# A change to a kernel

A Trainium2 kernel in raw Bass. Each change is traced through the code before it is run; then its result is given, and at the end why.

## The inputs

From the reference program:

~~~python
kernel_name = 'mk_gnn_resnorm_d2_gnn_r32_c5f608'
~~~

The reference program's inputs, by name, type and shape:

~~~text
x: float32 [10000, 512]
src: int32 [5000]
dst: int32 [5000]
edge_attr_512: float32 [5000, 512]
L0_gnn_W: float32 [512, 512]
L0_gnn_b: float32 [512]
L1_gnn_Wq: float32 [512, 512]
L1_gnn_bq: float32 [512]
L1_gnn_Wr: float32 [512, 1536]
L1_gnn_br: float32 [512]
L1_gnn_Wk: float32 [512, 512]
L1_gnn_bk: float32 [512]
L1_gnn_Wv: float32 [512, 512]
L1_gnn_bv: float32 [512]
L1_gnn_Wo: float32 [512, 512]
L1_gnn_bo: float32 [512]
L1_gnn_gamma: float32 [512]
L1_gnn_beta: float32 [512]
~~~

## The kernel

This version passes the check below. Parts that the changes do not touch are left out, as marked.

~~~python
from contextlib import ExitStack
import concourse.bass as bass
from concourse import mybir
F32 = mybir.dt.float32
F32R = mybir.dt.float32r
BF16 = mybir.dt.bfloat16
I32 = mybir.dt.int32
ALU = mybir.AluOpType
ACT = mybir.ActivationFunctionType
AX = mybir.AxisListType
P = 128
N = 10000
E = 5000
D = 512
H = 8
K = D // P
NT = -(-N // P)
# ... lines 18 to 20 left out
BE = 2 * P
NB = EP // BE
# ... lines 23 to 27 left out
WR_EDGE, W0, WR_SRC, WR_DST, WQ, WK, WV, WO = range(8)
# ... lines 29 to 32 left out
HOMES = 12
def wait(eng, sem, count):
    if isinstance(count, int) and count <= 0:
        return
    eng.wait_ge(sem, count)
# ... lines 38 to 49 left out
    for first, last in zip(bounds, bounds[1:]):
# ... lines 51 to 55 left out
def load_x1(nc, g, i):
    n = min(4, NT - 4 * i)
    to = g.x1_homes[i % HOMES][:, 0:n * D].rearrange("p (t d) -> p t d", t=n)
    nc.sync.dma_start(to, g.x1_table[4 * i * P:(4 * i + n) * P, :].rearrange("(t p) d -> p t d", p=P)).then_inc((g.node_in + g.x1_out)[i % HOMES], 16)
class Shared:
    pass
def gnn_kernel(nc, x, dst_in, src_in, eid_in, ea, weights, br, bv, rows, out):
# ... lines 63 to 74 left out
    g.x1_table = dram("x1_table", [NP, D], F32)
    g.coef_table = dram("coef_table", [NB, H, 2 * BE], F32)
    g.msg_table = dram("msg_table", [EP + P, D], F32)
    with ExitStack() as whole:
# ... lines 79 to 84 left out
        g.ps = banks(whole, "ps")
# ... lines 86 to 88 left out
        g.node_in = [sem(f"node_rows_in{s}") for s in range(8)]
# ... lines 90 to 125 left out
        g.over_hi = sb(whole, "rows_over_w_hi", [P, NW, K * D])
        g.over_lo = sb(whole, "rows_over_w_lo", [P, NW, K * D])
# ... lines 128 to 130 left out
        g.ones = sb(whole, "ones", [P, P])
        g.eps = sb(whole, "eps", [P, 1])
# ... lines 133 to 145 left out
        def w(half, slot, k, lo=0, n=D):
            return half[:, slot, k * D + lo:k * D + lo + n]
        def product(pe, to, left, right, first, last, onto=False):
# ... lines 149 to 151 left out
        g.acc_x = sb(whole, "acc_x", [P, D])
        g.acc_xx = sb(whole, "acc_xx", [P, D])
        g.sum_y = sb(whole, "sum_y", [P, D])
        g.sum_xx = sb(whole, "sum_xx", [P, D])
        g.sb, g.sem, g.banks, g.w, g.product = sb, sem, banks, w, product
        g.w_half, g.load_half = w_half, load_half
        with ExitStack() as front:
# ... lines 159 to 166 left out
            node = node_stage(nc, g)
# ... lines 168 to 200 left out
def prologue_stage(nc, g):
    sb, sem = g.sb, g.sem
    R = 4
# ... lines 204 to 206 left out
    with ExitStack() as ctx:
# ... lines 208 to 224 left out
        ps = g.ps
# ... lines 226 to 238 left out
        x_in = g.x_in = [sem(f"x_rows_and_dinv_in{s}") for s in range(R)]
# ... lines 240 to 261 left out
    def sync_program(sp):
# ... lines 263 to 276 left out
        for to, of in ((g.sdst, g.dst_in), (g.ssrc, g.src_in), (g.seid, g.eid_in)):
# ... lines 278 to 282 left out
        for i, (of, o) in enumerate(((g.sdst, 0), (g.ssrc, 0), (g.seid, 0), (g.sdst, 1))):
# ... lines 284 to 359 left out
    def scalar_program(act):
# ... lines 361 to 423 left out
        for j in range(NB + 1):
            one, two = first_and_second(j)
            next_one, next_two = first_and_second(j + 1)
            if j == NB:
                first, second, third, fourth = ahead(j)
# ... lines 429 to 453 left out
    def gpsimd_program(pool):
        def rows_of(table, to, t, i):
# ... lines 456 to 503 left out
    def tensor_program(pe):
# ... lines 505 to 509 left out
        def edge_part(t):
# ... lines 511 to 514 left out
            for k in range(K):
# ... lines 516 to 518 left out
                mm = g.product(pe, ps_r[t % 2][:], [h[:, t % R, k, :] for h in (ea_hi, ea_lo)],
# ... lines 520 to 542 left out
        for t in range(ET):
            mm = pe.matmul(ps_back[0][:, 0:NT], ix.hot_low[:, t, :], ix.hot_high[:, t, :], start=t == 0, stop=t == ET - 1)
# ... lines 545 to 562 left out
        for j in range(NB + 1):
            one, two = first_and_second(j)
            next_one, next_two = first_and_second(j + 1)
            if j == NB:
                first, second, third, fourth = ahead(j)
# ... lines 568 to 723 left out
def node_stage(nc, g):
    sb, sem = g.sb, g.sem
    with ExitStack() as ctx:
        RX = 8
        RS = 4
        RY = 4
# ... lines 730 to 735 left out
        x1 = sb(ctx, "node_x1", [P, RY, D])
        stats = sb(ctx, "node_stats", [P, RY, 6])
        mv = sb(ctx, "node_mv", [P, RY, 4])
        root = sb(ctx, "node_root", [P, RY, 1])
        ps = g.ps
        ps_t, ps_o = ps[0:2], ps[4:8]
# ... lines 742 to 751 left out
        x_in, rn_in = g.node_in, g.sum_in
# ... lines 753 to 761 left out
    def sync_program(sp):
        def load_later(i):
            g.load_half(sp, g.w_half(g.over_lo, i + EARLY), i + EARLY).then_inc(later_in, 16)
        def step(j, s, on):
            if isinstance(j, int) and j == 11:
                load_later(0)
            if s == 0 and not (isinstance(j, int) and (j < FIRST_PIECE or j + 8 >= AFTER_PIECES)):
                sp.wait_ge(later_in, (j - FIRST_PIECE) * 2 + 16)
                load_later((j - FIRST_PIECE) // 8 + 1)
            if on(0) and not (isinstance(j, int) and j < RX):
                wait(sp, y_ok, j - RX + 1)
                sp.dma_start(xr[:, s, :], g.x[bass.ds(j * P, P), :]).then_inc(x_in[s], 16)
            if on(10):
                q = (s - 10) % RY
                sp.wait_ge(x1_ok, j - 9)
                sp.dma_start(g.x1_table[bass.ds((j - 10) * P, P), :], x1[:, q, :]).then_inc(x1_out[q], 16)
        sweep(sp, NT, 10, 8, 16, step)
        sp.wait_ge(b_in, 64)
        for s in range(RY):
            sp.wait_ge(x1_out[s], 16 * ((NT - 1 - s) // RY + 1))
# ... lines 782 to 794 left out
        for acc in (g.acc_x, g.acc_xx, g.sum_y, g.sum_xx):
# ... lines 796 to 877 left out
    def tensor_program(pe):
# ... lines 879 to 883 left out
        def step(j, s, on):
            if on(5):
                q = (s - 5) % 2
                to = ps_o[(s - 5) % 4][:]
                pe.wait_ge(lo_ok, j - 4)
                pe.wait_ge(seed_ok, j - 4)
                for k in range(K):
                    mm = g.product(pe, to, [h[:, q, k, :] for h in (g_hi, g_lo)],
# ... lines 892 to 903 left out
    return sync_program, scalar_program, gpsimd_program, tensor_program, vector_program
def edge_stage(nc, g):
    sb, sem = g.sb, g.sem
    SN = 4
    with ExitStack() as ctx:
# ... lines 909 to 911 left out
        again = sb(ctx, "dst_rows_again", [P, 2, D])
        vt = sb(ctx, "v_turned", [P, 2, K, BE])
        both = sb(ctx, "dst_rows_and_msg", [P, 2, D])
        k_rows = sb(ctx, "k_rows", [P, 2, D])
        expo = sb(ctx, "expo", [H, 2, BE])
        total = sb(ctx, "total", [H, 2, BE + 1])
# ... lines 918 to 925 left out
        node = sb(ctx, "node_rows", [P, SN, D])
        bq_row = sb(ctx, "bq_row", [P, D])
        bk_row = g.bk_row
        ps = g.ps
        ps_r, ps_qk, ps_t, ps_o = ps[0:2], ps[2:4], ps[4:6], ps[6:8]
        def scores(b):
            bank = ps_t[1] if isinstance(b, int) and b == NB - 1 else ps_o[1]
            return bank[0:H, 0:BE]
        xt = [h[:, W0, :].rearrange("p (o k e) -> p o k e", o=2, k=K) for h in (g.w_hi, g.w_lo)]
# ... lines 935 to 948 left out
        q_mm, q_ok, k_mm, k_ok = sem("q_product"), sem("q_rows_ok"), sem("k_product"), sem("k_rows_ok")
        v_mm, v_ok = sem("v_product"), sem("v_ok")
        qk_ok, score_ok, a_t = sem("qk_multiplied"), sem("score_ok"), sem("score_turned")
        gap_ok, exp_ok, cp_ok = sem("gaps_ok"), sem("exp_ok"), sem("coef_ok")
        cp_out, coef_in = sem("coef_stored"), sem("coef_in")
        mul_ok, scan_ok, s_hi, s_lo = sem("v_weighted"), sem("v_summed"), sem("sum_high"), sem("sum_low")
        o_mm, u_ok, m_added, uu_ok, uu_added, xx_ok, xx_added = (sem(n) for n in (
            "o_product", "dst_rows_and_msg_ok", "msg_added", "sums_squared", "sum_squares_added", "dst_rows_squared", "dst_squares_added"))
# ... lines 957 to 963 stand in the diff
        mine = sem("edge_vector_step")
        MINE = 5
        coef_wide = sem("coef_wide")
        Z = NB - 1
        pick = part[0:H, 0, 0, :].rearrange("h (k p) -> h k p", k=K)
        wide = ps_t + ps_r
        late = [again, rows[:, :, 0, :], rows[:, :, 1, :]]
# ... lines 971 to 976 stand in the diff
            return LAST if isinstance(i, int) and i == NT - 1 else P
    def sync_program(sp):
        sp.dma_start(bq_row[:], g.rows[1:2, :].to_broadcast([P, D])).then_inc(const_in, 16)
        def step(j, s, on):
            if on(4):
                for q in range(2):
                    sp.wait_ge(u_ok, 2 * (j - 4) + q + 1)
                    sp.dma_start(g.msg_table[bass.ds((j - 4) * BE + q * P, P), :], both[:, q, :]).then_inc(u_out[q], 16)
# ... lines 985 to 990 left out
            if on(2):
# ... lines 992 to 996 left out
                for half in range(2):
                    of = c.rearrange("(k two) n -> two k n", two=2)[half:half + 1, :, :]
                    sp.dma_start(coef[half * 64:(half + 1) * 64, :, :, :].rearrange("p k c e -> p k (c e)"),
                                 of.to_broadcast([64, K, 2 * BE])).then_inc(coef_in, 16)
            if on(1):
                wait(sp, sq_added, SN * (j - 1))
                for q in range(SN):
                    i = (j - 1) * SN + q
                    if isinstance(i, int) and i >= NT:
                        continue
                    sp.dma_start(node[:, q, :], g.x1_table[bass.ds(i * P, P), :]).then_inc(node_in, 16)
        sweep(sp, NB, 4, 2, 6, step, tail=False)
        def store_u(b):
            for q in range(2):
                sp.wait_ge(u_ok, 2 * b + q + 1)
                sp.dma_start(g.msg_table[b * BE + q * P:b * BE + (q + 1) * P, :], late_u[max(b - Z + 2, 0)][:, q, :]).then_inc(u_out[q], 16)
        store_u(Z - 3)
        sp.wait_ge(r_mm, 2 * NB)
        for i in range(4):
            load_x1(nc, g, i)
        sp.wait_ge(scan_ok, K * (Z - 1))
# ... lines 1018 to 1034 stand in the diff
            sp.wait_ge(u_out[q], 16 * NB)
    def gpsimd_program(pool):
        def gather(j, s, q):
            t = 2 * j + q
            first = isinstance(j, int) and j < 2
            if not (isinstance(j, int) and j == 0):
                if q == 0 and not first:
                    pool.wait_ge(part_in[(s - 1) % 2], 2 * landed(j, s, 1, 2))
                pool.wait_ge(turned, 4 * (j - 1) + 3 + q)
            if not first:
                nc.gpsimd.tensor_copy(idx[:, q, :], g.edge_idx[:, bass.ds(t, 1), 0:3].rearrange("p t c -> p (t c)")).then_inc(idx_ok, 1)
                wait_alone(pool, idx_ok, t - 3, g.passed)
            for o in range(2):
                at = g.edge_idx[:, t, 1 + o:2 + o] if first else idx[:, q, 1 + o:2 + o]
                nc.gpsimd.indirect_dma_start(out=rows[:, q, o, :], out_offset=None, in_=g.x1_table,
                                             in_offset=bass.IndirectOffsetOnAxis(ap=at, axis=0)).then_inc(rows_in[q], 16)
        def gather_part(j, s, q):
            first = isinstance(j, int) and j < 2
            if q == 0 and not first:
                wait_alone(pool, r_turned, 2 * (j - 1), g.passed)
            at = g.edge_idx[:, 2 * j + q, 0:1] if first else idx[:, q, 0:1]
            nc.gpsimd.indirect_dma_start(out=part[:, s, q, :], out_offset=None, in_=g.edge_part,
                                         in_offset=bass.IndirectOffsetOnAxis(ap=at, axis=0)).then_inc(part_in[s], 16)
        for r, out in enumerate(g.x1_out):
# ... lines 1059 to 1063 left out
        nc.gpsimd.memset(total[:, :, 0:1], 0.0).then_inc(init_ok, 1)
        def weigh(b):
            for q in range(2):
                pool.wait_ge(k_ok, 2 * b + q + 1)
                nc.gpsimd.tensor_tensor(k_rows[:, q, :], k_rows[:, q, :], q_rows[:, q, :], ALU.mult).then_inc(qk_ok, 1)
        def step(j, s, on):
# ... lines 1070 to 1075 left out
            if on(2):
                weigh(j - 2)
                pool.wait_ge(node_in, 16 * nodes_up_to(j - 2))
                for q in range(SN):
                    i = (j - 2) * SN + q
                    wait(pool, x_added, i)
                    r = slice(0, n_nodes(i))
                    nc.gpsimd.tensor_tensor(g.acc_x[r, :], g.acc_x[r, :], node[r, q, :], ALU.add).then_inc(x_added, 1)
            if on(4):
                for q in range(2):
                    t = 2 * (j - 4) + q
                    pool.wait_ge(xx_ok, t + 1)
                    wait(pool, xx_added, t)
                    nc.gpsimd.tensor_tensor(g.sum_xx[:], g.sum_xx[:], again[:, q, :], ALU.add).then_inc(xx_added, 1)
            if on(3):
                for q in range(2):
                    t = 2 * (j - 3) + q
                    wait(pool, xx_added, t - 1)
                    nc.gpsimd.tensor_copy(idx2[:, q, :], g.edge_idx[:, bass.ds(t, 1), 2]).then_inc(again_idx, 1)
                    wait_alone(pool, again_idx, t + 1, g.passed)
                    nc.gpsimd.indirect_dma_start(out=again[:, q, :], out_offset=None, in_=g.x1_table,
                                                 in_offset=bass.IndirectOffsetOnAxis(ap=idx2[:, q, :], axis=0)).then_inc(again_in[q], 16)
        sweep(pool, NB, 4, 2, 6, step, tail=False)
        def add_nodes(b):
            pool.wait_ge(node_in, 16 * nodes_up_to(b))
            for i in range(SN * b, nodes_up_to(b)):
                pool.wait_ge(x_added, i)
                n = slice(0, n_nodes(i))
                nc.gpsimd.tensor_tensor(g.acc_x[n, :], g.acc_x[n, :], node[n, i - SN * b, :], ALU.add).then_inc(x_added, 1)
        def take_node_squares(b, dst_squares):
            for i in range(SN * b, nodes_up_to(b)):
                pool.wait_ge(sq_ok, i + 1)
                pool.wait_ge(sq_added, i)
# ... lines 1109 to 1124 stand in the diff
                if i == 0:
                    pool.wait_ge(xx_added, t - 1)
                elif i == 1:
                    pool.wait_ge(turned, 4 * NB)
                nc.gpsimd.indirect_dma_start(out=late[i][:, q, :], out_offset=None, in_=g.x1_table,
                                             in_offset=bass.IndirectOffsetOnAxis(ap=g.edge_idx[:, t, 2:3], axis=0)).then_inc(late_in[i][0][q], 16)
        pool.wait_ge(r_turned, 2 * (NB - 1))
        nc.gpsimd.affine_select(out=pick, in_=g.ones[0:H, :].unsqueeze(1).to_broadcast([H, K, P]), compare_op=ALU.is_ge, fill=0.0, base=0,
                                pattern=[[P, K], [1, P]], channel_multiplier=-(D // H)).then_inc(init_ok, 1)
        pool.wait_ge(init_ok, 4)
        nc.gpsimd.affine_select(out=pick, in_=pick, compare_op=ALU.is_ge, fill=0.0, base=D // H - 1,
# ... lines 1136 to 1144 stand in the diff
                act.wait_ge(r_mm, 2 * j) if o == 0 else act.wait_ge(q_mm, 2 * j)
            for q in range(2):
                act.wait_ge(turned, 4 * j + 2 * o + q + 1)
                nc.scalar.copy(xt[0][:, o, :, q * P:(q + 1) * P], ps_t[q][:].rearrange("p (k e) -> p k e", k=K)).then_inc(x_hi, 1)
        def r_high(b):
            for q in range(2):
                act.wait_ge(r_turned, 2 * b + q + 1)
                nc.scalar.copy(rt[0][:, :, q * P:(q + 1) * P], ps_r[q][:].rearrange("p (k e) -> p k e", k=K)).then_inc(r_hi, 1)
        def step(j, s, on):
            if on(4):
                for q in range(2):
                    t = 2 * (j - 4) + q
                    act.wait_ge(m_added, t + 1)
                    nc.scalar.activation(ps_o[q][:], both[:, q, :], ACT.Square).then_inc(uu_ok, 1)
                    nc.scalar.activation(again[:, q, :], again[:, q, :], ACT.Square).then_inc(xx_ok, 1)
            if on(3):
                act.wait_ge(scan_ok, K * (j - 3) + K)
                wait(act, o_mm, 2 * (j - 3))
                nc.scalar.copy(st[0], vt[:, (s - 3) % 2, :, :]).then_inc(s_hi, 1)
# ... lines 1164 to 1167 left out
            if on(2):
                act.wait_ge(gap_ok, j - 1)
                nc.scalar.activation(expo[:], expo[:], ACT.Exp, scale=float(D // H) ** -0.5).then_inc(exp_ok, 1)
                for q in range(SN):
                    i = (j - 2) * SN + q
                    act.wait_ge(x_added, i + 1)
                    r = slice(0, n_nodes(i))
                    nc.scalar.activation(node[r, q, :], node[r, q, :], ACT.Square).then_inc(sq_ok, 1)
            if on(0):
                high(j, 1)
            if on(1):
                act.wait_ge(v_mm, j)
                if isinstance(j, int) and j == 1:
                    act.wait_ge(bias_step, BIASES)
                wait(act, s_lo, j - 2)
# ... lines 1183 to 1193 stand in the diff
        def node_squares(b):
            for i in range(SN * b, nodes_up_to(b)):
                act.wait_ge(x_added, i + 1)
                n = slice(0, n_nodes(i))
                nc.scalar.activation(node[n, i - SN * b, :], node[n, i - SN * b, :], ACT.Square).then_inc(sq_ok, 1)
        def sum_high(b):
# ... lines 1200 to 1206 stand in the diff
        sum_high(Z - 2)
        exponents(Z)
        act.wait_ge(v_mm, NB)
# ... lines 1210 to 1223 stand in the diff
            for q in range(2):
                dve.wait_ge(x_hi, 4 * j + 2 * o + q + 1)
                v.tensor_tensor(xt[1][:, o, :, q * P:(q + 1) * P], ps_t[q][:].rearrange("p (k e) -> p k e", k=K),
                                xt[0][:, o, :, q * P:(q + 1) * P].bitcast(F32), ALU.subtract).then_inc(x_lo, 1)
        def maxima(b, s):
# ... lines 1229 to 1231 left out
            v.tensor_scalar(st0, goes_b[:, s, :], 1.0, -START, ALU.subtract, ALU.mult).then_inc(mine, 1)
# ... lines 1233 to 1239 left out
            v.tensor_tensor(expo[:, 0, :], expo[:, 0, :], m[:, 1:], ALU.subtract)
            v.tensor_tensor(expo[:, 1, :], scores(b), m[:, 1:], ALU.subtract).then_inc(gap_ok, 1)
        def coefficients(b, s):
            z = total[:, s, :]
# ... lines 1244 to 1246 left out
            v.tensor_copy(total[:, 1 - s, 0:1], z[:, BE:BE + 1])
# ... lines 1248 to 1251 left out
        def weigh_v(b, s):
            dve.wait_ge(coef_in, 32 * b + 32)
# ... lines 1254 to 1266 left out
        def sum_low(b, s):
            dve.wait_ge(s_hi, b + 1)
            v.tensor_tensor(st[1], vt[:, s, :, :], st[0].bitcast(F32), ALU.subtract).then_inc(s_lo, 1)
        def add_q(b, q):
            dve.wait_ge(q_mm, 2 * b + q + 1)
            wait(dve, qk_ok, 2 * (b - 1) + q + 1)
            v.tensor_tensor(q_rows[:, q, :], ps_qk[q][:], bq_row[:], ALU.add).then_inc(q_ok, 1)
        def add_k(b, q):
            dve.wait_ge(k_mm, 2 * b + q + 1)
            v.tensor_tensor(k_rows[:, q, :], ps_qk[q][:], bk_row[:], ALU.add).then_inc(k_ok, 1)
        def sum_scores(b, q):
            dve.wait_ge(qk_ok, 2 * b + q + 1)
            wait(dve, a_t, b)
            v.tensor_reduce(score[:, q, :], k_rows[:, q, :].rearrange("p (h d) -> p h d", h=H), AX.X, ALU.add).then_inc(score_ok, 1)
# ... lines 1281 to 1298 left out
        def step(j, s, on):
# ... lines 1300 to 1341 left out
            if on(2):
                for q in range(SN):
# ... lines 1344 to 1348 left out
                    rows_of = slice(0, n_nodes(i))
                    v.tensor_tensor(g.acc_xx[rows_of, :], g.acc_xx[rows_of, :], node[rows_of, q, :], ALU.add).then_inc(sq_added, 1)
        sweep(dve, NB, 4, 2, 6, step, tail=False)
        def add_rows(b, q, o, rows_of, rows_sem, rows_count, to):
            t = 2 * b + q
            dve.wait_ge(o_mm, t + 1)
            dve.wait_ge(rows_sem[q], rows_count)
            if to is k_rows:
                dve.wait_ge(score_ok, 2 * NB)
            else:
                dve.wait_ge(u_out[q], 16 * b)
                dve.wait_ge(uu_ok, t - 1)
            v.scalar_tensor_tensor(to[:, q, :], o[q][:], g.is_last[:, t:t + 1], rows_of[:, q, :], ALU.mult, ALU.add).then_inc(u_ok, 1)
# ... lines 1362 to 1365 left out
        def add_sum_squares(b, q, o):
            t = 2 * b + q
            dve.wait_ge(uu_added, t)
            dve.wait_ge(uu_ok, t + 1)
            v.tensor_tensor(g.acc_xx[:], g.acc_xx[:], o[q][:], ALU.add).then_inc(uu_added, 1)
        def late_rows(i, q):
            add_rows(Z - 2 + i, q, late_o[i], late[i], late_in[i][0], late_in[i][1], late_u[i])
            add_messages(Z - 2 + i, q, late_o[i])
        for q in range(2):
            add_k(Z - 1, q)
        for q in range(2):
            add_rows(Z - 3, q, ps_o, again, again_in, 16 * (Z - 2), both)
            add_messages(Z - 3, q, ps_o)
        for q in range(2):
            sum_scores(Z - 1, q)
        dve.wait_ge(sq_added, SN * (Z - 1))
        for q in range(2):
            add_sum_squares(Z - 3, q, ps_o)
# ... lines 1384 to 1397 left out
        for q in range(2):
            dve.wait_ge(k_ok, 2 * Z + q + 1)
            v.tensor_tensor(k_rows[:, q, :], k_rows[:, q, :], q_rows[:, q, :], ALU.mult).then_inc(qk_ok, 1)
# ... lines 1401 to 1409 left out
        late_rows(0, 0)
        sum_low(Z - 1, (Z - 1) % 2)
        late_rows(0, 1)
        for q in range(2):
            add_sum_squares(Z - 2, q, late_o[0])
        def last_low(m):
            dve.wait_ge(s_hi, Z + m + 1)
            v.tensor_tensor(rt[1][:, m, :], vt[:, Z % 2, m, :], rt[0][:, m, :].bitcast(F32), ALU.subtract).then_inc(s_lo, 1)
        dve.wait_ge(v_ok, K * NB)
        dve.wait_ge(mul_ok, 2 * Z)
        for m in range(K):
            to = vt[:, Z % 2, m, :]
            dve.wait_ge(coef_wide, m + 1)
            v.tensor_tensor(to, to, wide[m][:, BE:], ALU.mult).then_inc(mul_ok, 1)
            dve.wait_ge(mul_ok, 2 * Z + m + 1)
            v.tensor_tensor_scan(to, wide[m][:, 0:BE], to, carry[:, m:m + 1], ALU.mult, ALU.add).then_inc(scan_ok, 1)
# ... lines 1426 to 1440 stand in the diff
                i = 4 * j + 2 * o + q
                pe.wait_ge(rows_in[q], 32 * j + 32)
                wait(pe, x_lo, i - 1)
# ... lines 1444 to 1446 left out
        def by_columns(slots, parts, ms):
            n = len(slots) * K
            for m in ms:
                for i in range(n):
                    slot, k = slots[i // K], i % K
                    mm = g.product(pe, two(ps_r)[m // 2][:, m % 2, :], [g.w(h, slot, k, m * P, P) for h in (g.w_hi, g.w_lo)],
                                   parts(i // K, k), i == 0, i == n - 1)
            return mm
        def by_rows(to, left, slot):
            for k in range(K):
                mm = g.product(pe, to, left(k), [g.w(h, slot, k) for h in (g.w_hi, g.w_lo)], k == 0, k == K - 1)
            return mm
        def sources(b, q):
            for i in range(2 * K):
                o, k = i // K, i % K
                mm = g.product(pe, ps_r[q][:], [h[:, o, k, q * P:(q + 1) * P] for h in xt],
                               [g.w(h, (WR_SRC, WR_DST)[o], k) for h in (g.w_hi, g.w_lo)], i == 0, i == 2 * K - 1)
            mm.then_inc(r_mm, 1)
# ... lines 1465 to 1470 left out
        def turn_scores(b):
            pe.wait_ge(score_ok, 2 * b + 2)
            if not (isinstance(b, int) and b == Z):
                wait(pe, uu_added, 2 * b - 2)
# ... lines 1475 to 1477 left out
        def messages(b, q):
            wait(pe, uu_added, 2 * (b - 1) + q + 1)
# ... lines 1480 to 1483 left out
            by_rows(ps_o[q][:], lambda k: [h[:, k, q * P:(q + 1) * P] for h in st], WO).then_inc(o_mm, 1)
        def keys(b, q):
            pe.wait_ge(q_ok, 2 * b + q + 1)
            by_rows(ps_qk[q][:], lambda k: [h[:, k, q * P:(q + 1) * P] for h in rt], WK).then_inc(k_mm, 1)
        def queries(b, q):
            wait(pe, k_ok, 2 * (b - 1) + q + 1)
            by_rows(ps_qk[q][:], lambda k: [h[:, 1, k, q * P:(q + 1) * P] for h in xt], WQ).then_inc(q_mm, 1)
        def left_r(o, k):
            return [h[:, k, :] for h in rt]
        def step(j, s, on):
            if isinstance(j, int) and j == 0:
                pe.wait_ge(bias_step, BIAS_SPLIT)
                by_rows(ps_qk[0][:], lambda k: [h[:, k, 0:P] for h in rt], WK).then_inc(bias_step, 1)
                for m in range(K):
                    for k in range(K):
                        mm = g.product(pe, two(ps_r)[m // 2][:, m % 2, 0:P], [g.w(h, WV, k, m * P, P) for h in (g.w_hi, g.w_lo)],
# ... lines 1500 to 1523 left out
            if on(1):
                pe.wait_ge(r_lo, 2 * j)
                by_columns([WV], left_r, range(K)).then_inc(v_mm, 1)
                for q in range(2):
                    keys(j - 1, q)
        sweep(pe, NB, 3, 2, 6, step, tail=False)
# ... lines 1530 to 1542 left out
        by_columns([WV], left_r, range(2, K)).then_inc(v_mm, 1)
# ... lines 1544 to 1553 left out
        for q in range(2):
            by_rows(late_o[1][q][:], lambda k: [h[:, k, q * P:(q + 1) * P] for h in st], WO).then_inc(o_mm, 1)
        pe.wait_ge(uu_added, 2 * (Z - 1))
        for k in range(K):
            pe.wait_ge(s_lo, Z + k + 1)
            for q in range(2):
                mm = g.product(pe, late_o[2][q][:], [h[:, k, q * P:(q + 1) * P] for h in rt], [g.w(h, WO, k) for h in (g.w_hi, g.w_lo)], k == 0, k == K - 1)
                if k == K - 1:
                    mm.then_inc(o_mm, 1)
    return sync_program, scalar_program, gpsimd_program, tensor_program, vector_program
def finish_stage(nc, g):
    sb, sem = g.sb, g.sem
# ... lines 1566 to 1572 stand in the diff
    with ExitStack() as ctx:
        more = sb(ctx, "fin_x1_more", [P, HOMES - 8, K * D])
        consts = sb(ctx, "fin_consts", [P, 3, K])
        mean = sb(ctx, "fin_mean", [P, K])
# ... lines 1577 to 1579 left out
        lo = sb(ctx, "fin_factor_lo", [P, 2, K])
        lo_turned = sb(ctx, "fin_shift_lo_turned", [P, K])
        mirror = sb(ctx, "fin_mirror", [P, P])
# ... lines 1583 to 1590 left out
        root = sb(ctx, "fin_root", [P, RM, 1])
# ... lines 1592 to 1594 left out
        ps = g.ps
        g.x1_homes = g.x1_homes + [more[:, i, :] for i in range(HOMES - 8)]
        scale = ps[1]
        sum_banks = ps[3:8] + [ps[0], ps[2]]
        def quarter(slot, j):
            return slot[:, j % 4 * D:(j % 4 + 1) * D]
        def x1(j):
            return quarter(g.x1_homes[j // 4 % HOMES], j)
        def u(j):
            return quarter((g.over_lo[:, WK, :], g.over_lo[:, WV, :], u_more)[j // 4 % 3], j)
        def y(j):
            return quarter((g.over_lo, g.over_hi)[j // 4 % 2][:, WO, :], j)
# ... lines 1607 to 1615 left out
        sums_ok = g.sums_ok
        u_ok, tot_ok, var_ok, std_ok, mirrored = (sem(n) for n in (
            "fin_x_copied", "fin_totals", "fin_var_ok", "fin_std", "fin_mirrored"))
        split_ok, rows_ok, wide_ok, shift_ok = (sem(n) for n in (
            "fin_factors_split", "fin_rows_spread", "fin_scale_spread", "fin_shift_ok"))
        u_in = g.sum_in + g.x_in[2:4] + g.part_in + g.x_in[0:2] + g.again_in
        x_in = g.node_in + g.x1_out
        x_before = [landed(NT - 1 - s, 0, 0, 8) for s in range(8)] + [landed(NT - 1 - s, 0, 0, 4) for s in range(4)]
        u_before = [landed(NT - 1 - s, 0, 0, 4) for s in range(4)] + [32 * ET // 4] * 2 + [32 * NB // 2] * 2 + [32 * ET // 4 + 16] * 2 + [16 * (NB - 2)] * 2
        us_ok, pool_ok, sum_ok, stat_ok, root_ok, scale_ok, norm_ok = (sem(n) for n in (
            "fin_u_scaled_in_psum", "fin_u_scaled_by_pool", "fin_y_summed", "fin_stat", "fin_root_ok", "fin_scale_ok", "fin_norm"))
        open_ok = g.open_ok
        BANKS = 4 + len(sum_banks)
        SCALE_IN_PSUM, SCALE_ROW = 1, 2
# ... lines 1630 to 1648 stand in the diff
            if j % 8 == 0 and 4 * i < NT:
                sp.wait_ge(sum_ok, 4 * (i - HOMES) + 4)
                load_x1(nc, g, i)
            r = LAST if j == NT - 1 else P
            sp.wait_ge(norm_ok, j + 1)
            sp.dma_start(g.out[j * P:j * P + r, :], y(j)[0:r, :]).then_inc(y_out[j % RY], 16)
        sp.wait_ge(const_in, 128)
        for s in range(RY):
            sp.wait_ge(y_out[s], y_before[s] + 16 * ((NT - 1 - s) // RY + 1))
    def gpsimd_program(pool):
        pool.wait_ge(g.coef_scanned, K * (NB - 1))
        nc.gpsimd.affine_select(out=mirror[:], in_=g.ones[:], compare_op=ALU.is_equal, fill=0.0, base=1 - P, pattern=[[1, P]], channel_multiplier=1).then_inc(mirrored, 1)
        for out in g.u_out:
            pool.wait_ge(out, 16 * NB)
        for k in range(NT + LATE):
            if k < NT:
                pool.wait_ge(u_ok, k + 1)
                nc.gpsimd.indirect_dma_start(out=u(k), out_offset=None, in_=g.msg_table,
                                             in_offset=bass.IndirectOffsetOnAxis(ap=g.last_edge[:, k:k + 1], axis=0),
                                             bounds_check=EP - 1, oob_is_err=False).then_inc(u_in[k % R], 16)
            j = k - LATE
            if j >= 0 and by_pool(j):
                pool.wait_ge(wide_ok, SCALE_ROW)
                pool.wait_ge(u_in[j % R], u_before[j % R] + 16 * (j // R + 1))
                nc.gpsimd.tensor_tensor(u(j), u(j), scale_row[:], ALU.mult).then_inc(pool_ok, 1)
# ... lines 1674 to 1695 stand in the diff
        pe.wait_ge(shift_ok, K)
        for j in range(NT):
            if by_pool(j):
                wait(pe, norm_ok, j - 6)
                pe.wait_ge(u_ok, j + 1)
                pe.matmul(bank(j), ones_r[:], shift[:].rearrange("p k n -> p (k n)"), start=True, stop=False)
                pe.matmul(bank(j), g.ident[:], x1(j), start=False, stop=False)
                pe.wait_ge(pool_ok, scaled_by_pool(j))
                pe.matmul(bank(j), g.ident[:], u(j), start=False, stop=True).then_inc(sum_ok, 1)
            else:
                pe.wait_ge(u_ok, j + 1)
                pe.wait_ge(us_ok, scaled_in_psum(j))
# ... lines 1708 to 1724 stand in the diff
        act.wait_ge(split_ok, 4)
        for k in range(K):
# ... lines 1727 to 1735 stand in the diff
                act.wait_ge(stat_ok, 2 * j + 2)
                n = j % 2 + 1
                nc.scalar.activation(root[:, m:m + n, :], mv[:, m:m + n, 1:2], ACT.Sqrt, bias=g.eps[:]).then_inc(root_ok, 1)
            j = k - NORM
# ... lines 1740 to 1743 left out
    def vector_program(dve):
        v = nc.vector
        steps = g.steps
        def then(ins):
# ... lines 1748 to 1756 stand in the diff
        then(v.tensor_scalar(mean[:], ps[0][:, 0:K], 1.0 / N, None, ALU.mult))
        then(v.tensor_tensor(var[:], mean[:], mean[:], ALU.mult))
        then(v.scalar_tensor_tensor(var[:], ps[0][:, K:2 * K], 1.0 / N, var[:], ALU.mult, ALU.subtract))
        v.tensor_scalar(var[:], var[:], 0.0, None, ALU.max).then_inc(var_ok, 1)
        then(v.tensor_tensor(mean[:], mean[:], consts[:, 0, :], ALU.add))
        then(v.tensor_tensor(mean[:], consts[:, 0, :], mean[:], ALU.subtract))
# ... lines 1763 to 1765 left out
        v.tensor_copy(hi[:, 0, :], factor[:, 0, :]).then_inc(split_ok, 1)
        dve.wait_ge(split_ok, 1)
        v.tensor_tensor(lo[:, 0, :], factor[:, 0, :], hi[:, 0, :].bitcast(F32), ALU.subtract).then_inc(split_ok, 1)
        v.tensor_tensor(scale_hi[:], g.ident[:].unsqueeze(1).to_broadcast([P, K, P]),
                        hi[:, 0, :].bitcast(F32).unsqueeze(2).to_broadcast([P, K, P]), ALU.mult).then_inc(split_ok, 1)
        then(v.tensor_tensor(mean[:], mean[:], factor[:, 0, :], ALU.mult))
        then(v.tensor_tensor(factor[:, 1, :], mean[:], consts[:, 2, :], ALU.add))
        v.tensor_copy(hi[:, 1, :], factor[:, 1, :]).then_inc(split_ok, 1)
        dve.wait_ge(split_ok, 4)
        v.tensor_tensor(lo[:, 1, :], factor[:, 1, :], hi[:, 1, :].bitcast(F32), ALU.subtract).then_inc(split_ok, 1)
        dve.wait_ge(mirrored, 2)
        v.tensor_copy(lo_turned[:], ps[2][:, 0:K]).then_inc(split_ok, 1)
        dve.wait_ge(split_ok, 6)
# ... lines 1779 to 1785 stand in the diff
            if j < NT and not by_pool(j):
                dve.wait_ge(u_in[j % R], u_before[j % R] + 16 * (j // R + 1))
                wait(dve, norm_ok, j - 6)
# ... lines 1789 to 1792 left out
            if pair:
                dve.wait_ge(root_ok, done // 2 + 1)
                v.reciprocal(rstd[:, m:m + n, :], root[:, m:m + n, :]).then_inc(scale_ok, 1)
            j = k - STATS
            if 0 <= j < NT:
                dve.wait_ge(sum_ok, j + 1)
# ... lines 1799 to 1806 left out
    return sync_program, scalar_program, gpsimd_program, tensor_program, vector_program
_OUTS = [((N, D), "float32")]
def kernel(**inputs):
# ... lines 1810 to 1813 left out
    def padded(rows, n, fill=0):
        to = np.full((n,) + rows.shape[1:], fill, rows.dtype)
        to[:rows.shape[0]] = rows
        return to
# ... lines 1818 to 1837 left out
~~~

## The check

Each version is built for the chip and then run in the instruction-level simulator with its race detector on. The run must end, and the outputs must be finite and agree with the reference within bounds. A version can fail by a data race, a semaphore race, a deadlock, NaN or inf, wrong values, a read of memory that it has not written, or a refusal by the build. The simulator fills memory that was never written with NaN and refuses most reads of bytes that still belong to an earlier tile.

## Change 1, to the kernel above

~~~diff
--- before.py
+++ after.py
@@ -957,7 +957,7 @@
         u_out = [sem(f"dst_rows_and_msg_out{s}") for s in range(2)]
         g.u_out = u_out
         g.v_mm, g.k_mm, g.o_mm, g.coef_scanned, g.s_lo = v_mm, k_mm, o_mm, scan_ok, s_lo
-        g.uu_ok, g.uu_added, g.xx_added = uu_ok, uu_added, xx_added
+        g.uu_ok, g.uu_added, g.xx_added, g.u_ok = uu_ok, uu_added, xx_added, u_ok
         sums_ok = g.sums_ok = sem("fin_sums")
         node_in = sem("node_in")
         sq_ok, sq_added, x_added = sem("square_ok"), sem("square_added"), sem("node_added")
@@ -971,6 +971,8 @@
         late_in = [(again_in, 16 * NB - 32), (rows_in, 32 * NB + 16), (g.x_in, 32 * ET // 4 + 16)]
         late_u = [both, both, k_rows]
         late_o = [ps_o, ps_qk, ps_o]
+        late_sq = g.over_lo[:, W0, :].rearrange("p (t d) -> p t d", t=4)
+        g.last_u, g.last_square = k_rows, g.over_hi[:, W0, 0:D]
         def nodes_up_to(b):
             return min(SN * (b + 1), NT) if isinstance(b, int) else SN * (b + 1)
         def n_nodes(i):
@@ -1018,17 +1020,24 @@
         sp.wait_ge(cp_ok, Z)
         c = g.coef_table[Z - 1, :, :]
         sp.dma_start(c, expo[:].rearrange("h c e -> h (c e)")).then_inc(cp_out, 16)
+        sp.wait_ge(sq_added, SN * Z)
+        for q in range(NT - SN * Z):
+            sp.dma_start(node[:, q, :], g.x1_table[(SN * Z + q) * P:(SN * Z + q + 1) * P, :]).then_inc(node_in, 16)
         sp.wait_ge(cp_out, 16 * Z)
         for half in range(2):
             of = c.rearrange("(k two) n -> two k n", two=2)[half:half + 1, :, :]
             sp.dma_start(coef[half * 64:(half + 1) * 64, :, :, :].rearrange("p k c e -> p k (c e)"), of.to_broadcast([64, K, 2 * BE])).then_inc(coef_in, 16)
+        sp.wait_ge(coef_in, 32 * Z)
         sp.wait_ge(q_mm, 2 * NB)
         for i in range(4, 6):
             load_x1(nc, g, i)
-        sp.wait_ge(sq_added, SN * Z)
-        for q in range(NT - SN * Z):
-            sp.dma_start(node[:, q, :], g.x1_table[(SN * Z + q) * P:(SN * Z + q + 1) * P, :]).then_inc(node_in, 16)
-        for b in range(Z - 2, NB):
+        store_u(Z - 2)
+        sp.wait_ge(k_mm, 2 * NB)
+        sp.wait_ge(v_mm, NB)
+        for i in range(6, 8):
+            load_x1(nc, g, i)
+        g.load_consts(sp)
+        for b in range(Z - 1, NB):
             store_u(b)
         sp.wait_ge(const_in, 80)
         for q in range(2):
@@ -1109,16 +1118,15 @@
                 pool.wait_ge(xx_added, dst_squares)
                 n = slice(0, n_nodes(i))
                 nc.gpsimd.tensor_tensor(g.sum_xx[n, :], g.sum_xx[n, :], node[n, i - SN * b, :], ALU.subtract).then_inc(sq_added, 1)
-        def add_dst_squares(b, rows_of, nodes):
-            for q in range(2):
-                t = 2 * b + q
-                pool.wait_ge(xx_ok, t + 1)
-                pool.wait_ge(xx_added, t)
-                pool.wait_ge(sq_added, nodes)
-                nc.gpsimd.tensor_tensor(g.sum_xx[:], g.sum_xx[:], rows_of[:, q, :], ALU.add).then_inc(xx_added, 1)
+        def add_dst_squares(t, rows_of, nodes):
+            pool.wait_ge(xx_ok, t + 1)
+            pool.wait_ge(xx_added, t)
+            pool.wait_ge(sq_added, nodes)
+            nc.gpsimd.tensor_tensor(g.sum_xx[:], g.sum_xx[:], rows_of, ALU.add).then_inc(xx_added, 1)
         weigh(Z - 1)
         add_nodes(Z - 1)
-        add_dst_squares(Z - 3, again, SN * (Z - 1))
+        for q in range(2):
+            add_dst_squares(2 * (Z - 3) + q, again[:, q, :], SN * (Z - 1))
         for i in range(3):
             for q in range(2):
                 t = 2 * (Z - 2 + i) + q
@@ -1136,9 +1144,15 @@
                                 pattern=[[-P, K], [-1, P]], channel_multiplier=D // H).then_inc(init_ok, 1)
         take_node_squares(Z - 1, 2 * (Z - 2))
         add_nodes(Z)
+        for q in range(2):
+            pool.wait_ge(late_in[2][0][q], late_in[2][1])
+            pool.wait_ge(x_added, NT + q)
+            nc.gpsimd.tensor_tensor(g.acc_x[:], g.acc_x[:], late[2][:, q, :], ALU.subtract).then_inc(x_added, 1)
         take_node_squares(Z, 2 * (Z - 2))
-        for i in range(3):
-            add_dst_squares(Z - 2 + i, late[i], NT)
+        for i in range(4):
+            add_dst_squares(2 * (Z - 2) + i, late_sq[:, i, :], NT)
+        for q in range(2):
+            add_dst_squares(2 * Z + q, again[:, q, :], NT)
     def scalar_program(act):
         def high(j, o):
             if not (isinstance(j, int) and j == 0):
@@ -1183,11 +1197,14 @@
                 for m in range(K):
                     nc.scalar.activation(vt[:, (s - 1) % 2, m, :], two(ps_r)[m // 2][:, m % 2, :], ACT.Identity, bias=g.bv_col[:, m:m + 1]).then_inc(v_ok, 1)
         sweep(act, NB, 4, 2, 6, step, tail=False)
-        def squares(b, u, rows_of, to):
-            for q in range(2):
-                act.wait_ge(m_added, 2 * b + q + 1)
-                nc.scalar.activation(to[q][:], u[:, q, :], ACT.Square).then_inc(uu_ok, 1)
-                nc.scalar.activation(rows_of[:, q, :], rows_of[:, q, :], ACT.Square).then_inc(xx_ok, 1)
+        def sum_square(b, q, u, to):
+            act.wait_ge(m_added, 2 * b + q + 1)
+            nc.scalar.activation(to[q][:], u[:, q, :], ACT.Square).then_inc(uu_ok, 1)
+        def row_square(b, q, rows_of):
+            nc.scalar.activation(rows_of[:, q, :], rows_of[:, q, :], ACT.Square).then_inc(xx_ok, 1)
+        def late_row_square(i, q):
+            act.wait_ge(late_in[i][0][q], late_in[i][1])
+            nc.scalar.activation(late_sq[:, 2 * i - 2 + q, :], late[i][:, q, :], ACT.Square).then_inc(xx_ok, 1)
         def exponents(b):
             act.wait_ge(gap_ok, b + 1)
             nc.scalar.activation(expo[:], expo[:], ACT.Exp, scale=float(D // H) ** -0.5).then_inc(exp_ok, 1)
@@ -1200,7 +1217,9 @@
             act.wait_ge(scan_ok, K * b + K)
             act.wait_ge(o_mm, 2 * b)
             nc.scalar.copy(st[0], vt[:, b % 2, :, :]).then_inc(s_hi, 1)
-        squares(Z - 3, both, again, ps_o)
+        for q in range(2):
+            sum_square(Z - 3, q, both, ps_o)
+            row_square(Z - 3, q, again)
         exponents(Z - 1)
         node_squares(Z - 1)
         r_high(Z)
@@ -1210,14 +1229,27 @@
         act.wait_ge(s_lo, Z - 1)
         for m in range(K):
             nc.scalar.activation(vt[:, Z % 2, m, :], two(ps_r)[m // 2][:, m % 2, :], ACT.Identity, bias=g.bv_col[:, m:m + 1]).then_inc(v_ok, 1)
+        node_squares(Z)
+        act.wait_ge(q_mm, 2 * NB)
+        for i in (1, 2):
+            for q in range(2):
+                late_row_square(i, q)
         sum_high(Z - 1)
-        squares(Z - 2, late_u[0], late[0], late_o[0])
-        node_squares(Z)
+        act.wait_ge(k_mm, 2 * NB)
+        for q in range(2):
+            sum_square(Z - 2, q, late_u[0], late_o[0])
+            row_square(Z - 2, q, late[0])
+            g.copy_ahead(act, q)
         for m in range(K):
             act.wait_ge(scan_ok, K * Z + m + 1)
             nc.scalar.copy(rt[0][:, m, :], vt[:, Z % 2, m, :]).then_inc(s_hi, 1)
-        squares(Z - 1, late_u[1], late[1], late_o[1])
-        squares(Z, late_u[2], late[2], late_o[2])
+            g.copy_ahead(act, 2 + m)
+        for q in range(2):
+            sum_square(Z - 1, q, late_u[1], late_o[1])
+        act.wait_ge(u_ok, 2 * Z + 1)
+        nc.scalar.activation(late_o[2][0][:], late_u[2][:, 0, :], ACT.Square).then_inc(uu_ok, 1)
+        act.wait_ge(u_ok, 2 * Z + 2)
+        nc.scalar.activation(g.last_square, late_u[2][:, 1, :], ACT.Square).then_inc(uu_ok, 1)
     def vector_program(dve):
         v = nc.vector
         def low(j, o):
@@ -1426,15 +1458,21 @@
             if m >= 1:
                 last_low(m - 1)
         last_low(K - 1)
-        for i in (1, 2):
-            for q in range(2):
-                late_rows(i, q)
-        dve.wait_ge(x_added, NT)
-        dve.wait_ge(m_added, 2 * NB)
+        for q in range(2):
+            late_rows(1, q)
+        dve.wait_ge(x_added, NT + 2)
+        dve.wait_ge(m_added, 2 * Z)
         v.tensor_tensor(g.sum_y[:], g.sum_y[:], g.acc_x[:], ALU.add).then_inc(sums_ok, 1)
-        for i in (1, 2):
-            for q in range(2):
-                add_sum_squares(Z - 2 + i, q, late_o[i])
+        dve.wait_ge(uu_added, 2 * (Z - 1))
+        dve.wait_ge(sq_added, NT)
+        dve.wait_ge(xx_added, 2 * NB)
+        v.tensor_tensor(g.acc_xx[:], g.acc_xx[:], g.sum_xx[:], ALU.subtract).then_inc(sums_ok, 1)
+        for q in range(2):
+            add_rows(Z, q, late_o[2], late[2], late_in[2][0], late_in[2][1], late_u[2])
+        dve.wait_ge(sums_ok, 2)
+        for q in range(2):
+            add_sum_squares(Z - 1, q, late_o[1])
+        add_sum_squares(Z, 0, late_o[2])
     def tensor_program(pe):
         def turn(j, o):
             for q in range(2):
@@ -1566,7 +1604,7 @@
     R = 12
     RY = 8
     RM = 8
-    AHEAD = 10
+    AHEAD, AHEAD_EARLY = 10, 6
     PAIR, NORM = 12, 15
     STATS, PAIRED = 2, 4
     LATE = 4
@@ -1630,19 +1668,24 @@
         y_out = g.w_in[1:5] + g.row_out[0:2] + g.u_out
         y_before = [32] * 3 + [16] + [16 * ET // 4] * 2 + [16 * NB] * 2
         mine = g.step_v
-    def sync_program(sp):
+    def load_consts(sp):
         sp.wait_ge(g.coef_scanned, K * (NB - 1))
         for i in range(3):
             sp.dma_start(consts[:, i, :], g.rows[3 + i:4 + i, :].rearrange("a (k p) -> p (a k)", p=P), allow_slow_non_contiguous=True).then_inc(const_in, 16)
-        sp.wait_ge(g.k_mm, 2 * NB)
-        sp.wait_ge(g.v_mm, NB)
-        for i in range(6, 8):
-            load_x1(nc, g, i)
+    def copy_ahead(act, j):
+        i = j // 4
+        act.wait_ge(x_in[i % HOMES], x_before[i % HOMES] + 16 * (i // HOMES + 1))
+        wait(act, sum_ok, j - R + 1)
+        nc.scalar.copy(u(j), x1(j)).then_inc(u_ok, 1)
+    g.load_consts, g.copy_ahead = load_consts, copy_ahead
+    def sync_program(sp):
         sp.wait_ge(g.o_mm, 2 * NB)
         sp.wait_ge(g.uu_ok, 2 * NB)
-        sp.wait_ge(g.uu_added, 2 * NB)
+        sp.wait_ge(g.uu_added, 2 * NB - 1)
         sp.wait_ge(g.xx_added, 2 * NB)
         for i in range(8, HOMES):
+            if i == HOMES - 1:
+                sp.wait_ge(tot_ok, 1)
             load_x1(nc, g, i)
         for j in range(NT):
             i = HOMES + j // 8
@@ -1674,22 +1717,29 @@
     def tensor_program(pe):
         def write_whole(to):
             pe.matmul(to[:], g.w(g.w_hi, WO, 0, 0, P), g.w(g.w_hi, WO, 0), start=True, stop=True).then_inc(open_ok, 1)
+        def total(i, of, first=False):
+            for k in range(K):
+                mm = pe.matmul(ps[0][:, i * K + k:i * K + k + 1], of[:, k * P:(k + 1) * P], g.ones[:, 0:1],
+                               start=first and k == 0, stop=True, skip_group_check=True)
+            return mm
         pe.wait_ge(g.coef_scanned, K * NB)
-        for i, acc in enumerate((g.sum_y, g.acc_xx)):
-            pe.wait_ge(sums_ok, i + 1)
-            for k in range(K):
-                mm = pe.matmul(ps[0][:, i * K + k:i * K + k + 1], acc[:, k * P:(k + 1) * P], g.ones[:, 0:1], start=True, stop=True)
-        mm.then_inc(tot_ok, 1)
-        pe.wait_ge(g.uu_added, 2 * NB)
+        pe.wait_ge(sums_ok, 1)
+        total(0, g.sum_y, True)
+        for q in range(2):
+            pe.wait_ge(g.u_ok, 2 * NB - 1 + q)
+            total(0, g.last_u[:, q, :])
+        pe.wait_ge(g.uu_ok, 2 * NB)
+        total(1, g.last_square)
+        pe.wait_ge(g.uu_added, 2 * NB - 1)
+        total(1, g.acc_xx).then_inc(tot_ok, 1)
         for whole in sum_banks[0:5]:
             write_whole(whole)
-        pe.wait_ge(split_ok, 3)
+        pe.wait_ge(mirrored, 1)
+        pe.wait_ge(split_ok, 5)
+        pe.matmul(ps[2][:, 0:K], mirror[:], lo[:, 1, :], start=True, stop=True).then_inc(mirrored, 1)
         pe.wait_ge(rows_ok, K)
         pe.matmul(scale[:], ones_r[:], scale_hi[:].rearrange("p k n -> p (k n)"), start=True, stop=False)
         pe.matmul(scale[:], ones_r[:], scale_lo[:].rearrange("p k n -> p (k n)"), start=False, stop=True).then_inc(wide_ok, 1)
-        pe.wait_ge(mirrored, 1)
-        pe.wait_ge(split_ok, 5)
-        pe.matmul(ps[2][:, 0:K], mirror[:], lo[:, 1, :], start=True, stop=True).then_inc(mirrored, 1)
         pe.wait_ge(split_ok, 6)
         for whole in sum_banks[5:7]:
             write_whole(whole)
@@ -1708,17 +1758,10 @@
                 pe.matmul(bank(j), ones_r[:], shift[:].rearrange("p k n -> p (k n)"), start=False, stop=False, skip_group_check=True)
                 pe.matmul(bank(j), g.ident[:], x1(j), start=False, stop=True, skip_group_check=True).then_inc(sum_ok, 1)
     def scalar_program(act):
-        def copy(j):
-            i = j // 4
-            act.wait_ge(x_in[i % HOMES], x_before[i % HOMES] + 16 * (i // HOMES + 1))
-            wait(act, sum_ok, j - R + 1)
-            nc.scalar.copy(u(j), x1(j)).then_inc(u_ok, 1)
-        act.wait_ge(g.k_mm, 2 * NB)
-        act.wait_ge(g.v_mm, NB)
-        for j in range(AHEAD):
-            copy(j)
+        nc.scalar.activation(root[:, 0, :], g.eps[:], ACT.Sqrt)
         act.wait_ge(var_ok, 1)
         nc.scalar.activation(var[:], var[:], ACT.Sqrt, bias=g.eps[:]).then_inc(std_ok, 1)
+        copy_ahead(act, AHEAD_EARLY)
         act.wait_ge(split_ok, 2)
         for k in range(K):
             nc.scalar.activation(scale_lo[:, k, :], g.ident[:], ACT.Copy, scale=lo[:, 0, k:k + 1]).then_inc(rows_ok, 1)
@@ -1727,9 +1770,11 @@
             nc.scalar.activation(shift_hi[:, k, :], g.ident[:], ACT.Copy, scale=hi[:, 1, k:k + 1].bitcast(F32)).then_inc(rows_ok, 1)
         act.wait_ge(wide_ok, SCALE_IN_PSUM)
         nc.scalar.copy(scale_row[:], scale[:]).then_inc(wide_ok, 1)
+        for j in range(AHEAD_EARLY + 1, AHEAD):
+            copy_ahead(act, j)
         for k in range(AHEAD, NT + NORM):
             if k < NT:
-                copy(k)
+                copy_ahead(act, k)
             j = k - PAIR
             if 0 <= j < NT and (j % 2 == 1 or j == NT - 1):
                 m = j // 2 * 2 % RM
@@ -1748,9 +1793,7 @@
             steps[0] += 1
             ins.then_inc(mine, 1)
             dve.wait_ge(mine, steps[0])
-        dve.wait_ge(g.uu_added, 2 * NB)
         dve.wait_ge(g.xx_added, 2 * NB)
-        v.tensor_tensor(g.acc_xx[:], g.acc_xx[:], g.sum_xx[:], ALU.subtract).then_inc(sums_ok, 1)
         v.tensor_copy(ones_r[:], g.ones[:])
         dve.wait_ge(const_in, 128)
         dve.wait_ge(tot_ok, 1)
@@ -1779,7 +1822,7 @@
         for k in range(K):
             dve.wait_ge(rows_ok, K + k + 1)
             v.scalar_tensor_tensor(shift[:, k, :], mirror[:], lo_turned[:, k:k + 1], shift_hi[:, k, :], ALU.mult, ALU.add).then_inc(shift_ok, 1)
-        dve.wait_ge(wide_ok, SCALE_ROW)
+        dve.wait_ge(wide_ok, SCALE_IN_PSUM)
         dve.wait_ge(open_ok, BANKS)
         for k in range(NT + PAIRED + 1):
             j = k
~~~

### Trace

1. Hunks in order.
   - `g.u_ok` exports the edge `u_ok`.
   - New views: `late_sq` (four D-wide quarters of `over_lo` W0), `g.last_u` = `k_rows`, `g.last_square` in `over_hi` W0.
   - Edge sync: the node reload moves ahead of the last `coef` load; a `coef_in` wait, homes 6 and 7, and the `consts` load are inserted.
   - Pool: `add_dst_squares` goes per t; two subtractions from `acc_x` are added.
   - ACT: late squares go to `late_sq`, six `copy_ahead` calls are interleaved, the last block is squared from `u_ok`.
   - DVE tail: `sums_ok` rises twice, and the last row square is not added by DVE.
   - Finish: home 11 waits on `tot_ok`; totals accumulate in `ps[0]`; the `ps[2]` matmul moves; a Sqrt warm-up writes `root`; the final DVE wait drops to `SCALE_IN_PSUM`.

2. Sizes. NT = 79, with 16 rows in the last tile. `2 * (Z - 1)` is the start of the next-to-last block. With ET = 40, NB = 20 and Z = 19, `SN * Z` = 76, so three node tiles reload and `NT` closes the count.

3. Does the sync wait `sq_added, SN * Z` before the `coef` load for block 18 make a cycle? It needs `take_node_squares(18, 34)`, hence ACT's `node_squares(18)` and `xx_added` 34. The latter comes from block 16 (`add_dst_squares(2 * (Z - 3) + q, ...)`), whose ACT and DVE work stands before any use of the block 18 coefficients. The pool gathers also wait `turned, 4 * NB`. The turns of block 19 seem to belong to the last PE sweep trip, though part of the PE code is left out. No cycle is visible. The node slots are overwritten only after the 76 subtractions.

4. Sync then waits `q_mm` 40, stores block 17, and waits `k_mm` 40 and `v_mm` 20. DVE's `add_rows` for block 18 needs `u_out[q]` 16*18, which includes the block 17 store, and that store is issued before the new waits. Block 19 goes to `k_rows` and waits `score_ok, 2 * NB` instead. No cycle.

5. `late_sq` lies over `xt[1]`, and `g.last_square` over `xt[0]`. Could PE still read them? The last readers are `queries(19, q)`. ACT executes `act.wait_ge(q_mm, 2 * NB)` before the first `late_row_square`, and `sources` is earlier still on PE. That closes the `xt` readers. The list of `x1_homes` is left out, so a home in W0 cannot be checked.

6. `xx_ok` counts: block 16 ends at 34. `late_row_square` (1,0), (1,1), (2,0), (2,1) give 35 to 38, and the in-place squares of `again` give 39 and 40. Pool reads `late_sq[0..3]` with t = 34..37, waiting 35..38, then `again` with t = 38, 39. Slots `2 * i - 2 + q` are 0, 1, 2, 3. The pairing is exact, and the sum does not depend on block labels.

7. Is `again` squared while DVE still needs its plain rows? `sum_square(Z - 2, q, ...)` first waits `m_added` 35 or 36, which DVE gives after `late_rows(0, q)`. Closed. `late[1]` and `late[2]` are no longer overwritten, so DVE, pool and ACT all read plain rows.

8. ACT order for a deadlock: `node_squares(19)` needs `add_nodes(19)`, which needs the sync reload of step 3. `q_mm` 40 needs block 19's queries. The printed PE tail puts block 18's product into `late_o[1]` = `ps_qk`, so queries and keys should precede it, and they do not need `s_hi` 19. `sum_high(18)` may then wait behind these without a cycle.

9. `copy_ahead` 0 to 5: `u(0..3)` is `over_lo` WK, guarded by the new `k_mm, 2 * NB` wait. `u(4)` and `u(5)` are WV, guarded by the earlier `act.wait_ge(v_mm, NB)`. Their x1 homes 0 and 1 are loaded after `r_mm` 40 and awaited through `x_in`. Calls 6, then 7..9, then from 10 run every index once and keep the `u_ok` order.

10. Values. The last block loses its `add_messages`. PE adds `g.last_u` whole, and pool subtracts `late[2][:, q, :]` from `acc_x` for both q, giving `x_added` 81 = `NT + 2`. DVE folds `acc_x` in after that count and `m_added` 38. This is consistent if `add_messages` adds only the message part, whose lines are left out. Squares: 36 counts plus three more give `uu_added` 39. The fortieth square is `g.last_square`, added by PE after `uu_ok` 40.

11. `ps[0]` totals. Only the first matmul has `start=True`; it clears the whole bank's bits. Columns 1..3 overwrite, both `last_u` passes accumulate, columns 4..7 overwrite with `last_square`, then add `acc_xx`. The Trainium skill's page "PSUM — Partial Sum Buffer" gives this rule for `first_mm`, and one opening matmul per bank keeps it. All operands are F32. `coef_scanned` 80 frees the bank from the wide coefficients.

12. Banks: `late_o[2][0]` is squared after `u_ok` 39, so DVE has left bank `ps[6]`; its second read uses `ps[7]`. The `write_whole` calls follow `uu_added` 39 and `u_ok` 40. The moved `ps[2]` matmul needs `split_ok` 5, which DVE reaches without PE's scale.

13. `k_rows` must live until the totals. Home 11 now waits `tot_ok`. Homes 8..10 start after `o_mm`, `uu_ok` and `xx_added` 40. The `root` warm-up follows `u_ok` 40, whose DVE producers follow `x_added` 81, `sq_added` 79 and `xx_added` 40, so pool's reads are over. `consts` is written earlier than before, after `scan_ok` 76. Which edge bytes lie under it is not printed.

14. `sp.wait_ge(const_in, 80)` now stands after three increments of `const_in` have been issued. Can it be met by them? If the first five loads were already awaited on a path to `scan_ok`, as use of `bq_row` by every `add_q` suggests, the value is at least 80 beforehand. The waits that would prove it for all five are left out. The later 128 is a full count.

15. The DVE wait falls from `SCALE_ROW` to `SCALE_IN_PSUM`. ACT's `nc.scalar.copy(scale_row[:], scale[:])` reads `ps[1]`, and the DVE scaling line is left out. Reading `scale_row` there would be a race. The semaphore `fin_u_scaled_in_psum` and the constant's name suggest that it reads `scale[:]`, which `wide_ok` 1 completes. The two engines may then read one bank together. The PSUM page says reads against reads collide on silicon; whether this check reports two reads is not shown.

16. Weighing. No cycle, count error or unordered write is established in the printed lines. The riskiest new access is PE reading `k_rows` after the edge stage, closed by `sp.wait_ge(tot_ok, 1)` before home 11. The open points are the shared read of `ps[1]`, which would be a bank conflict and ranks first, then `const_in` 80 and the bytes under `consts`. The forecast is a pass with a substantial reserve for B.

Verdict before the run: it passes the check (chance of passing: 60 in 100).

### Result

The version failed with a data race.

~~~text
PsumBankConflict: PSUM bank conflict (core 0): DVE READ(ps1) and the earlier Activation READ(ps1) both use PSUM bank 1, partitions 0-31, and nothing orders them: the earlier instruction is Activation instruction #1054 and engine DVE is only synchronized with Activation instructions through #1053.
Prior Instruction I-2665 : ACT TensorCopy wait:S[fin_scale_spread]>=1 out=[dt.float32@fin_scale_row_set:[[512, 128], [1, 512]]] in=[dt.float32@ps1_set:[[512, 128], [1, 512]]]  update:S[fin_scale_spread]++1
Current Instruction I-11369 : DVE TensorTensor wait:S[sum_rows_in0]>=336 out=[dt.float32@ps3_set:[[512, 128], [1, 512]]] in=[dt.float32@rows_over_w_lo_set+10240:[[16384, 128], [1, 512]], dt.float32@ps1_set:[[512, 128], [1, 512]]] op=AluOpType.mult  update:S[fin_u_scaled_in_psum]++1
~~~

## Trying a fix

Step 15 found it. The message's DVE multiply into ps3 reads `ps1` while ACT's `scale_row` copy, I-2665, reads it; `SCALE_IN_PSUM` is only PE's increment. DVE must wait for the copy's own increment, the second, so `SCALE_ROW` returns there. No other printed wait was lowered this way.

~~~diff
--- before.py
+++ after.py
@@ -1823,5 +1823,5 @@
             dve.wait_ge(rows_ok, K + k + 1)
             v.scalar_tensor_tensor(shift[:, k, :], mirror[:], lo_turned[:, k:k + 1], shift_hi[:, k, :], ALU.mult, ALU.add).then_inc(shift_ok, 1)
-        dve.wait_ge(wide_ok, SCALE_IN_PSUM)
+        dve.wait_ge(wide_ok, SCALE_ROW)
         dve.wait_ge(open_ok, BANKS)
         for k in range(NT + PAIRED + 1):
~~~

Count 2 on `wide_ok` needs PE's increment and the ACT copy's, so DVE's first read of `ps[1]` follows the copy. No cycle arises: before that copy ACT needs only splits, the copy of tile 6 and PE's scale, none of which needs the DVE loop. The remaining risk is a hidden fault later in the run, such as left-out buffer overlaps; a pass is more likely. Chance of passing: 88 in 100.

The patched version passed the check.

The run confirms that restoring `SCALE_ROW` clears the conflict and that no hidden fault reports; it was not run on a chip. The patch cures the fault and gives up only the overlap of DVE's first scaling with ACT's copy. The forecast's "ACT needs only splits, the copy of tile 6 and PE's scale" is false: `act.wait_ge(var_ok, 1)` also stands before the copy. DVE raises `var_ok` before its loop, so no cycle follows.

## Why change 1 failed

The deciding rule is in the Trainium skill's page "PSUM — Partial Sum Buffer": two different engines on one bank and quadrant at once collide, ScalarE read with VectorE read included, with status 1004 and mostly wrong data for the readers. Before the change, the wait for 2 on `wide_ok` kept DVE behind ACT's copy. On a chip the error and wrong data could follow whenever the two reads overlap.

The trace in hindsight. Step 15 found the exact pair and the right rule, then left it open with "whether this check reports two reads is not shown". Step 16 ranked it first yet forecast a pass. That doubt had little ground: the check fails a version by a data race, and the cited page counts reads against reads as a collision.

Step 15 also treated DVE's operand as a guess. The constant `SCALE_IN_PSUM`, the semaphore `fin_u_scaled_in_psum`, and PE's `pe.wait_ge(us_ok, scaled_in_psum(j))` beside the pool's own use of `scale_row[:]` made the PSUM read of `scale` likely enough to carry the verdict. The question left unasked was which other wait could order ACT's copy before DVE; the printed increments of `open_ok` are PE's, and the message shows that nothing else orders the two reads.

Step 3 speaks of "the 76 subtractions", which is false. The first 72 increments of `sq_added` come from DVE's additions to `acc_xx` in the sweep, and only the last four are the pool's subtractions. The order that the step draws from the count still holds.

Step 16's other open points, `const_in` 80 and the bytes under `consts`, are no second fault that the check reports: the patched version keeps both.

To carry over. When a wait on a PSUM bank is lowered from a consumer's count to the producer's, check whether the skipped increment belonged to another engine's access to that bank in the same 32-partition quadrant; two reads from ScalarE and VectorE need an order there too.
